# A change to a kernel

A Trainium2 kernel in raw Bass. Each change is traced through the code before it is run; then its result is given, and at the end why.

## The inputs

From the reference program:

~~~python
kernel_name = 'mk_flamingo_gated_d2_seqx_r4_9dbcd0'
~~~

The reference program's inputs, by name, type and shape:

~~~text
x: float32 [8, 512, 256]
ctx_1024: float32 [8, 512, 256]
g_xattn: float32 [2]
g_ffn: float32 [2]
L0_xattn_gamma_media: float32 [256]
L0_xattn_beta_media: float32 [256]
L0_xattn_gamma_lat: float32 [256]
L0_xattn_beta_lat: float32 [256]
L0_xattn_Wq: float32 [256, 1024]
L0_xattn_bq: float32 [1024]
L0_xattn_Wkv: float32 [256, 2048]
L0_xattn_bkv: float32 [2048]
L0_xattn_Wo: float32 [1024, 256]
L0_xattn_bo: float32 [256]
L0_ffn_Wg: float32 [256, 16]
L0_ffn_w1: float32 [16, 256, 1024]
L0_ffn_w2: float32 [16, 1024, 256]
L1_xattn_w_q: float32 [256, 256]
L1_xattn_w_k: float32 [256, 256]
L1_xattn_w_v: float32 [256, 256]
L1_xattn_w_o: float32 [256, 256]
L1_ffn_gate_w: float32 [8, 256]
L1_ffn_gate_bias: float32 [8]
L1_ffn_w1: float32 [8, 512, 256]
L1_ffn_w2: float32 [8, 256, 512]
L1_ffn_w3: float32 [8, 512, 256]
L1_ffn_sw1: float32 [512, 256]
L1_ffn_sw2: float32 [256, 512]
L1_ffn_sw3: float32 [512, 256]
~~~

## The kernel

This version passes the check below. Parts that the changes do not touch are left out, as marked.

~~~python
from contextlib import ExitStack
import numpy as np
import concourse.bass as bass
from concourse import mybir
ALU = mybir.AluOpType
ACT = mybir.ActivationFunctionType
AX = mybir.AxisListType
F32 = mybir.dt.float32
F32R = mybir.dt.float32r
I32 = mybir.dt.int32
P = 128
B, S, D = 8, 512, 256
TB = S // P
NT = B * TB
DC = D // P
# ... lines 16 to 19 left out
KV0 = 2 * S
KT0 = KV0 // P
# ... lines 22 to 35 left out
def layer0_attention(nc, t_in, K, tg, route, x1_dram, tables, qk_dram, blocks_dram):
    ident = K.ident
    with ExitStack() as ctx:
        def sb(name, shape, dt=F32):
            return ctx.enter_context(nc.sbuf_tensor("a_" + name, shape, dt))
        def sem(name):
            return ctx.enter_context(nc.semaphore("a_" + name))
        w_stage = sb("w_stage", [P, 2, 2, DC, DH0])
        wqk = [sb("wqk_hi", [P, 2, 2, DC, DH0], F32R), sb("wqk_lo", [P, 2, 2, DC, DH0], F32R)]
        wv = [sb("wv_hi", [P, DC, INNER], F32R), sb("wv_lo", [P, DC, INNER], F32R)]
        wo = [sb("wo_hi", [P, H0, D], F32R), sb("wo_lo", [P, H0, D], F32R)]
        affine = sb("affine", [P, 4, D])
        bias = sb("bias", [P, H0, 3])
        tbo = sb("tbo", [P, D])
        x_in = sb("x_in", [P, 2 * TB, D])
        y = sb("y", [P, 2 * TB, D])
        stats = sb("stats", [P, 2 * TB, 6])
        mv = sb("mv", [P, 2 * TB, 2])
        var = sb("var", [P, 2 * TB])
        rstd = sb("rstd", [P, 2 * TB])
        vtmp = sb("vtmp", [P, TB])
        consts = sb("consts", [P, 4])
        x_acc = route.x_acc
        kvT = [sb("kvT_hi", [P, DC, KV0], F32R), sb("kvT_lo", [P, DC, KV0], F32R)]
        zero = sb("zero", [P, 1024])
        blank = sb("blank", [P, RT, WIDE])
        zT = zero[:].rearrange("p (c n) -> p c n", c=DC)
        qT = [sb("qT_hi", [P, 2, S], F32R), sb("qT_lo", [P, 2, S], F32R)]
        kT = [sb("kT_hi", [P, 2, KV0], F32R), sb("kT_lo", [P, 2, KV0], F32R)]
        v = [sb("v_hi", [P, KT0, 2 * DH0], F32R), sb("v_lo", [P, KT0, 2 * DH0], F32R)]
        neg_max = sb("neg_max", [P, TB])
        row_sum = sb("row_sum", [P, 2, TB])
# ... lines 68 to 74 stand in the diff
        ps_s = ctx.enter_context(nc.psum_tensor("a_scores", [P, 2, KV0], F32))
        loaded = sem("loaded")
        lat_affine, media_affine, bias_load, wv_load, wo_load = (
            sem(name) for name in ("lat_affine", "media_affine", "bias_load", "wv_load", "wo_load"))
        cleared = sem("cleared")
        w_load = [sem("w_load_A"), sem("w_load_B")]
        w_split = sem("w_split")
        big_hi = sem("big_hi")
        wv_lo_done, wo_lo_done = sem("wv_lo_done"), sem("wo_lo_done")
        pool_step = sem("pool_step")
        set_up = sem("set_up")
        x_load = sem("x_load")
        stats_ready = sem("stats_ready")
        rstd_ready = sem("rstd_ready")
        y_ready = sem("y_ready")
        pj_full = sem("pj_full")
        pj_out = sem("pj_out")
        hi_done = sem("hi_done")
        s_full = sem("s_full")
        max_done = sem("max_done")
# ... lines 95 to 102 stand in the diff
        aggr_done = sem("aggr_done")
        acc_init = sem("acc_init")
        stored = sem("stored")
        (x_d, ctx_d, g_x, g_f, gm, bm, gl, bl, wq_d, bq_d, wkv_d, bkv_d, wo_d, bo_d) = t_in
        xv = x_d.rearrange("b (t p) d -> p b t d", p=P)
        cv = ctx_d.rearrange("b (t p) d -> p b t d", p=P)
        x1v = x1_dram.rearrange("b (t p) d -> p b t d", p=P)
        wq_v = wq_d.rearrange("(c p) (h d) -> p h c d", p=P, d=DH0)
        wk_v = wkv_d[:, 0:INNER].rearrange("(c p) (h d) -> p h c d", p=P, d=DH0)
        wv_v = wkv_d[:, INNER:].rearrange("(c p) n -> p c n", p=P)
# ... lines 113 to 118 stand in the diff
        def by_query(side, qt):
            return side[:, :, qt * P:(qt + 1) * P].rearrange("p k (a j) -> p k a j", a=4)
        def from_blocks(view):
            return view.rearrange("p (a k j) -> p k a j", a=4, k=KT0)
        def at(v4, i):
            return v4[:, bass.ds(i, 1)].rearrange("p o t d -> p (o t) d")
        FIRST = (("pro", 2), ("pro", 3), ("qk", 0), ("pro", 0), ("pro", 1), ("qk", 1), ("qk", 2))
# ... lines 126 to 142 stand in the diff
            if n == 0:
                steps = [step for step in steps if step[0] not in ("fin", "out") and step not in (("left", 3), ("right", 3))]
                steps.insert(steps.index(("qk", 2)) + 1, ("tb", 0))
            return steps
        def is_use(step):
            return step[0] in TURNS + ("qk", "v", "out", "pro", "zt", "lg", "cn", "tb") or step == ("fin", 1)
        def highs(step):
            return step[0] in TURNS + ("qk", "v", "pro") or step == ("fin", 1)
        START, HIGH_START, FIN_DONE, OUT_DONE, KEYS_DONE, TURNED, LAID = [7], [7], {}, {}, {0: 7}, {}, {}
        ROUTED = {}
        for n in range(B * H0):
            uses = [step for step in plan(n // 8, n % 8 // 2, n % 2) if is_use(step)]
            if ("qk", 2) in uses:
                KEYS_DONE[n + 1] = START[n] + max(uses.index(("qk", 1)), uses.index(("qk", 2))) + 1
            for j in range(1, 4, 2):
                if ("pro", j) in uses:
                    LAID[n, j // 2] = START[n] + uses.index(("pro", j)) + 1
            for qt in range(2, TB):
                if ("right", qt) in uses:
                    TURNED[n - (qt == 3), qt] = START[n] + uses.index(("right", qt)) + 1
            for use in (("zt", 1), ("lg", 0), ("cn", 0)):
                if use in uses:
                    ROUTED[use, n // 8 - 1] = START[n] + uses.index(use) + 1
# ... lines 166 to 181 left out
        def _(sp):
            dma = nc.sync.dma_start
            def load_x(b):
                dma(x_in[:, TB:, :], at(xv, b)).then_inc(x_load, 16)
            def load_ctx(b):
                dma(x_in[:, 0:TB, :], at(cv, b)).then_inc(x_load if b else media_affine, 16)
            def load_w(n, h, par):
                dma(w_stage[:, par, 0], at(wq_v, h)).then_inc(w_load[par], 16)
                dma(w_stage[:, par, 1], at(wk_v, h)).then_inc(w_load[par], 16)
            def load_row(i, row, sem_of):
                dma(affine[:, i], row.rearrange("(o d) -> o d", o=1).to_broadcast([P, D])).then_inc(sem_of, 16)
# ... lines 193 to 199 left out
            with nc.allow_non_contiguous_dma(reason="columns of biases, once"):
                dma(bias[:, :, 0], bq_d.rearrange("(h p) -> p h", p=P)).then_inc(bias_load, 16)
                dma(bias[:, :, 1], bkv_d[0:INNER].rearrange("(h p) -> p h", p=P)).then_inc(bias_load, 16)
                dma(bias[:, :, 2], bkv_d[INNER:].rearrange("(h p) -> p h", p=P)).then_inc(loaded, 16)
            load_w(1, 1, 1)
            dma(tbo[:], bo_d.rearrange("(o d) -> o d", o=1).to_broadcast([P, D])).then_inc(loaded, 16)
            dma(route.wg[:], route.wg_d.rearrange("(c p) e -> p c e", p=P)).then_inc(loaded, 16)
            sp.wait_ge(w_split, 1)
            load_w(2, 2, 0)
            sp.wait_ge(w_split, 2)
            load_w(3, 3, 1)
            zero_d = tables[0].rearrange("(p k r) d -> p k (r d)", p=P, r=1024 // D)
            blank_d = tables[1].rearrange("(j p t) d -> p j (t d)", p=P, t=RT)
            def clear(n):
                if n == 0:
                    sp.wait_ge(set_up, 1)
                    sp.wait_ge(K.filled, 11)
                some = zero_d[:, n * ZEROS // 8:(n + 1) * ZEROS // 8]
                if some.shape[1]:
                    dma(some, zero[:].rearrange("p (o n) -> p o n", o=1).to_broadcast([P, some.shape[1], 1024])).then_inc(cleared, 16)
                some = blank_d[:, n * NR // 8:(n + 1) * NR // 8]
                dma(some, blank[:].rearrange("p (o t) d -> p o (t d)", o=1).to_broadcast([P, some.shape[1], RT * WIDE])).then_inc(cleared, 16)
                par, c, empty = n // 4, n // 2 % 2, (32, 96)[n % 2]
                q_none = qk_dram[par, 0, c, empty:empty + 16].rearrange("r (j k) n -> r j (k n)", k=2)
# ... lines 224 to 243 stand in the diff
                    if b:
                        sp.wait_ge(pj_out, OUT_DONE[8 * b - 1])
                        dma(at(x1v, b - 1), x_acc[:, (b - 1) % 2]).then_inc(stored, 16)
                    if b < B - 1:
                        sp.wait_ge(acc_init, b + 1)
                        load_x(b + 1)
                        load_ctx(b + 1)
            for b in range(B):
                for hp in range(4):
                    step(b, hp, 0)
                    step(b, hp, 1)
            sp.wait_ge(stored, 16 * (B - 1))
            sp.wait_ge(cleared, N_CLEARED)
        @block.gpsimd
        def _(pool):
            g = nc.gpsimd
            K.fill(nc, pool)
            for i, value in enumerate((-0.5, EPS, DH0 ** -0.5, 0.0)):
                g.memset(consts[:, i:i + 1], value).then_inc(pool_step, 1)
            g.memset(flat(blank[:]), 0.0).then_inc(K.filled, 1)
            pool.wait_ge(K.filled, 10)
            g.iota(blank[:, :, D:D + 1].rearrange("p t o -> p (t o)").bitcast(I32), pattern=[[P, RT]], base=B * S,
# ... lines 266 to 298 left out
            def spread_ctx():
                pool.wait_ge(stats_ready, 2)
                g.tensor_tensor(rstd[:, 0:TB], var[:, 0:TB], const(0, [P, TB]), ALU.pow).then_inc(rstd_ready, 1)
            def normalise(b, half):
                tiles = slice(half * TB, half * TB + TB)
                every = [P, TB, D]
                gamma = affine[:, 2 * half:2 * half + 1].to_broadcast(every)
                beta = affine[:, 2 * half + 1:2 * half + 2].to_broadcast(every)
                std = rstd[:, tiles].rearrange("p (t o) -> p t o", o=1).to_broadcast(every)
                done = 8 + 6 * (b - 1) + (0 if half else 3)
                pool.wait_ge(rstd_ready, b + 2)
                g.tensor_tensor(y[:, tiles], x_in[:, tiles], mv[:, tiles, 0:1].to_broadcast(every), ALU.subtract).then_inc(scaled, 1)
                pool.wait_ge(scaled, done + 1)
                g.tensor_tensor(y[:, tiles], y[:, tiles], gamma, ALU.mult).then_inc(scaled, 1)
                pool.wait_ge(scaled, done + 2)
                g.tensor_tensor(y[:, tiles], y[:, tiles], std, ALU.mult).then_inc(scaled, 1)
                pool.wait_ge(scaled, done + 3)
                g.tensor_tensor(y[:, tiles], y[:, tiles], beta, ALU.add).then_inc(y_ready, 4)
            pool.wait_ge(pool_step, 4)
            inverse_std(0)
            split_w(0, 0, 32)
            spread_ctx()
            split_w(1, 1, 32)
# ... lines 322 to 328 stand in the diff
                if n + 2 < 8 * B:
                    split_w(n + 2, par, 32 * (4 * b + hp) + 64)
                if (hp, par) == (0, 1) and b:
                    route_inverse_std(route, pool, b - 1)
                if (hp, par) == (1, 1) and b < B - 1:
# ... lines 334 to 339 stand in the diff
                        pool.wait_ge(media_affine, 48)
                    normalise(b + 1, 2 - hp)
                if (hp, par) == (3, 1) and b:
                    if b == 1:
                        pool.wait_ge(cleared, N_CLEARED)
                    route_scatter(route, pool, b - 1)
            def pair(b, hp):
                step(b, hp, 0)
                step(b, hp, 1)
            batches(pool, pair)
        @block.scalar
        def _(act):
            a = nc.scalar.activation
            dma = nc.scalar.dma_start
            dma(tg[:, 0:2], g_x.rearrange("(o d) -> o d", o=1).to_broadcast([P, 2])).then_inc(wv_load, 16)
            dma(tg[:, 2:4], g_f.rearrange("(o d) -> o d", o=1).to_broadcast([P, 2])).then_inc(wv_load, 16)
            act.wait_ge(wv_load, 32)
            a(tg[:], tg[:], ACT.Tanh).then_inc(big_hi, 1)
            act.wait_ge(x_load, 16)
            act.wait_ge(media_affine, 48)
            act.wait_ge(lat_affine, 32)
            dma(wv_in.rearrange("p (c n) -> p c n", c=DC), wv_v).then_inc(wv_load, 16)
            def use_bank(use, u, bank, n, par, b):
                kind, j = use
                src = pj[:, bank, :]
                if not highs(use):
                    return
                if use == ("qk", 0) and n < 0:
                    act.wait_ge(set_up, 2)
                act.wait_ge(pj_full, u + 1)
                if kind == "qk":
                    i = min(j, 1)
                    a(qk_dst(0, j, 1 - par), src, ACT.Identity, bias=bias[:, (n + 1) % H0, i:i + 1]).then_inc(hi_done, 1)
                elif kind == "v":
                    a(flat(v[0][:, 2 * j:2 * j + 2, :]), src, ACT.Copy).then_inc(hi_done, 1)
                elif kind in TURNS:
                    half = TURNS.index(kind)
                    a(pT[0][:, 4 * half:4 * half + 4, j * P:(j + 1) * P], src.rearrange("p (k q) -> p k q", k=4), ACT.Copy).then_inc(hi_done, 1)
                elif kind == "pro":
                    c, half = j % 2, j // 2
                    a(kvT[0][:, c, half * S:(half + 1) * S], src, ACT.Copy).then_inc(hi_done, 1)
                else:
                    a(oT[0][:], src, ACT.Copy).then_inc(hi_done, 1)
            def staged_high(n, t):
                act.wait_ge(turned_back[t], 64 * n + 64)
# ... lines 385 to 394 stand in the diff
                use_bank(use, u, u % RING, -1, 1, 0)
                if use == ("pro", 1):
                    dma(wo_in.rearrange("p (h n) -> p h n", n=D), wo_v).then_inc(wo_load, 16)
                    act.wait_ge(wv_load, 48)
                    a(flat(wv[0][:]), wv_in, ACT.Copy).then_inc(big_hi, 1)
            def step(b, hp, par):
                n = 8 * b + 2 * hp + par
                u = START[n]
                late = None
                steps = [at for at in plan(b, hp, par) if at[0] != "tr"]
                for (kind, j), following in zip(steps, steps[1:] + [None]):
                    if kind == "scores" and following[0] not in ("fin", "scores"):
                        late = j
                        continue
                    if kind == "scores":
                        exp(n, j, par)
                    elif kind == "hi":
                        staged_high(n, j)
                    elif is_use((kind, j)):
                        use_bank((kind, j), u, u % RING, n, par, b + 1)
                        u += 1
                    if late is not None and kind != "left":
                        exp(n, late, par)
                        late = None
                    if n == 1 and (kind, j) == ("scores", 1):
# ... lines 420 to 426 stand in the diff
                step(b, hp, 1)
            batches(act, pair)
            for i, use in enumerate((("left", 3), ("right", 3), ("fin", 1))):
                use_bank(use, START[8 * B] + i, (START[8 * B] + i) % RING, 8 * B, 0, 0)
        @block.vector
        def _(dve):
            ve = nc.vector
            def lo(out, ps, hi_ap, bias_ap=None):
                if bias_ap is None:
                    return ve.tensor_tensor(out, ps, hi_ap.bitcast(F32), ALU.subtract)
                return ve.scalar_tensor_tensor(out, ps, bias_ap, hi_ap.bitcast(F32), ALU.add, ALU.subtract)
            def use_bank(use, u, k, bank, n, par, b):
                kind, j = use
                src = pj[:, bank, :]
                if highs(use):
                    dve.wait_ge(hi_done, k + 1)
                else:
                    dve.wait_ge(pj_full, u + 1)
                if kind == "qk":
                    i = min(j, 1)
                    lo(qk_dst(1, j, 1 - par), src, qk_dst(0, j, 1 - par), bias[:, (n + 1) % H0, i:i + 1]).then_inc(pj_out, 1)
                elif kind == "v":
                    lo(flat(v[1][:, 2 * j:2 * j + 2, :]), src, flat(v[0][:, 2 * j:2 * j + 2, :])).then_inc(pj_out, 1)
# ... lines 450 to 459 left out
                        dve.wait_ge(pj_out, u)
                        dve.wait_ge(acc_init, (n - 1) // 8 + 1)
                        dve.wait_ge(inv_done, n)
                    for t in range(2):
                        tile = x_acc[:, (n - 1) // 8 % 2, 2 * j + t]
                        last = ve.scalar_tensor_tensor(tile, src[:, t * D:(t + 1) * D], inv_sum[:, 1 - par, 2 * j + t:2 * j + t + 1], tile, ALU.mult, ALU.add)
                    last.then_inc(pj_out, 1)
                elif kind == "tb":
                    dve.wait_ge(loaded, 16 * N_CONST)
                    ve.tensor_tensor(tbo[:], tbo[:], src[:, 0:D], ALU.add).then_inc(pj_out, 1)
                    dve.wait_ge(pj_out, u + 1)
                    dve.wait_ge(big_hi, 1)
                    ve.tensor_scalar(tbo[:], tbo[:], tg[:, 0:1], None, ALU.mult).then_inc(set_up, 1)
                elif kind == "zt":
                    if n // 8 == 1 and j == 0:
                        dve.wait_ge(cleared, N_CLEARED)
                    ve.tensor_copy(zT[:, j], src).then_inc(pj_out, 1)
                elif kind == "lg":
                    ve.tensor_copy(flat(route.logits[:]), src[:, 0:TB * E0]).then_inc(pj_out, 1)
                elif kind == "cn":
                    ve.tensor_copy(flat(route.counts[:]), src[:, 0:2 * TB * E0]).then_inc(pj_out, 1)
                else:
                    lo(oT[1][:], src, oT[0][:]).then_inc(pj_out, 1)
# ... lines 483 to 491 stand in the diff
            def row_max(n, qt):
                dve.wait_ge(s_full, 4 * n + qt + 1)
                ve.tensor_reduce(neg_max[:, qt:qt + 1], ps_s[:, qt % 2, :], AX.X, ALU.max, negate=True).then_inc(max_done, 1)
            def invert_sums(n, par):
                dve.wait_ge(exp_done, 4 * n + 4)
                ve.reciprocal(inv_sum[:, par, :], row_sum[:, par, :]).then_inc(inv_done, 1)
            def first_statistics(half):
                done, tiles = 4 * (1 - half), slice(half * TB, half * TB + TB)
                for t in range(half * TB, half * TB + TB):
                    ve.bn_stats(stats[:, t, :], x_in[:, t, :]).then_inc(bn_done, 1)
                for i in range(TB):
                    dve.wait_ge(bn_done, done + i + 1)
                    ve.bn_aggr(mv[:, half * TB + i, :], stats[:, half * TB + i, :]).then_inc(aggr_done, 1)
                dve.wait_ge(aggr_done, done + TB)
                spread = flat(mv[:, tiles, 1:2])
                ve.tensor_scalar(var[:, tiles], spread, EPS, None, ALU.add).then_inc(stats_ready, 1)
            def statistics(b, part):
                T = 2 * TB
                if part == 0:
                    dve.wait_ge(x_load, 32 * b + 16)
                for t in ((0, 1, 2), (3, 4, 5), (6, 7))[part]:
                    if t:
# ... lines 514 to 562 left out
            def step(b, hp, par):
# ... lines 564 to 569 left out
                for kind, j in plan(b, hp, par):
# ... lines 571 to 602 left out
                    elif after == ("scores", 2):
                        if at == (0, 1) and not b:
                            dve.wait_ge(big_hi, 3)
                            ve.scalar_tensor_tensor(flat(wo[1][:]), wo_in, tg[:, 0:1], flat(wo[0][:]).bitcast(F32), ALU.mult, ALU.subtract).then_inc(wo_lo_done, 1)
# ... lines 607 to 610 left out
                        elif at == (2, 0) and b:
                            route_number(route, dve, b - 1)
                            route_choose(route, dve, b - 1)
                        elif at == (3, 0) and b:
                            route_number_rows(route, dve, b - 1)
                    elif after == ("scores", 3):
                        if at == (3, 1) and b:
                            route_locate(route, dve, b - 1)
                            route_keep(route, dve, b - 1)
            def pair(b, hp):
                step(b, hp, 0)
                step(b, hp, 1)
            batches(dve, pair)
            n, u = 8 * B, START[8 * B]
            invert_sums(n - 1, 1)
            for i, use in enumerate((("left", 3), ("right", 3), ("fin", 1), ("out", 0), ("out", 1))):
                use_bank(use, u + i, HIGH_START[n] + i, (u + i) % RING, n, 0, 0)
        @block.tensor
        def _(pe):
            t = nc.tensor
            def free_bank(u):
                if u >= RING:
                    pe.wait_ge(pj_out, u - RING + 1)
# ... lines 634 to 640 stand in the diff
                return last
            def use_bank(use, u, bank, n, par, b, hp):
                kind, j = use
                dst = pj[:, bank, :]
                if kind == "qk" and (n, int(j != 1)) in LAID:
                    pe.wait_ge(pj_out, LAID[n, int(j != 1)])
                if kind == "qk" and j == 0:
                    pe.wait_ge(w_split, n + 2)
                elif kind == "v" and j == 0:
                    pe.wait_ge(wv_lo_done, 1)
                elif kind == "tb":
                    pe.wait_ge(loaded, 16 * N_CONST)
                    pe.wait_ge(wo_load, 16)
                elif kind == "out" and j == 0:
                    pe.wait_ge(wo_lo_done, 1)
                    pe.wait_ge(pj_out, FIN_DONE[n - 1])
                elif kind == "lg":
                    pe.wait_ge(pj_out, ROUTED[("zt", 1), n // 8 - 1])
                elif kind == "pro" and j in (2, 0):
                    pe.wait_ge(y_ready, 8 * b + (4 if j == 2 else 8))
                elif kind == "left":
                    pe.wait_ge(exp_done, 4 * (n - (j == 3)) + j + 1)
                if use != ("fin", 1):
                    free_bank(u)
                if kind == "qk":
                    span = (slice(S, KV0), slice(0, S), slice(S, KV0))[j]
# ... lines 667 to 680 left out
                elif kind in TURNS:
                    for k in range(4):
                        kt = 4 * TURNS.index(kind) + k
                        last = t.transpose(dst[:, k * P:(k + 1) * P], prob[:, j, kt * P:(kt + 1) * P], ident[:])
# ... lines 685 to 712 left out
            for u, use in enumerate(FIRST):
                if use == ("qk", 0):
                    pe.wait_ge(pj_out, 2)
                elif use == ("qk", 1):
# ... lines 717 to 735 left out
            for i, use in enumerate((("left", 3), ("right", 3), ("fin", 0), ("fin", 1), ("out", 0), ("out", 1))):
# ... lines 737 to 755 left out
def normalise_and_score(nc, name, x_dram, wg_d, E, K, mv, z, x, ffn, logits):
    with ExitStack() as ctx:
        def sb(n, shape, dt=F32):
            return ctx.enter_context(nc.sbuf_tensor(name + n, shape, dt))
        def sem(n):
            return ctx.enter_context(nc.semaphore(name + n))
# ... lines 762 to 902 left out
class Route:
    def __init__(self, nc, ctx, K, tg, z, x_acc, wg_d, rows_d, route_row, route_w):
        def sb(name, shape, dt=F32):
            return ctx.enter_context(nc.sbuf_tensor("r_" + name, shape, dt))
        def sem(name):
            return ctx.enter_context(nc.semaphore("r_" + name))
        self.nc, self.K, self.tg, self.z, self.x_acc, self.wg_d, self.rows_d = nc, K, tg, z, x_acc, wg_d, rows_d
# ... lines 910 to 982 left out
def route_keep(r, dve, b):
# ... lines 984 to 993 left out
    ve.scalar_tensor_tensor(r.route_w[:, tiles], r.gate[:], r.tg[:, 2:3], r.valid[:], ALU.mult, ALU.mult).then_inc(r.step, 1)
# ... lines 995 to 1022 left out
def layer0_experts(nc, route, x1_dram, d_in, w1_d, w2_d, d_out, K):
    with ExitStack() as ctx:
        def sb(name, shape, dt=F32):
            return ctx.enter_context(nc.sbuf_tensor("e_" + name, shape, dt))
        def sem(name):
            return ctx.enter_context(nc.semaphore("e_" + name))
        def psum(name, banks):
            return ctx.enter_context(nc.psum_tensor("e_" + name, [P, banks, BANK], F32))
# ... lines 1031 to 1048 left out
        def steps(eng, step):
# ... lines 1050 to 1061 left out
        def _(sp):
# ... lines 1063 to 1083 left out
            steps(sp, step)
            sp.wait_ge(x1_stored, 16)
        @block.gpsimd
        def _(pool):
# ... lines 1088 to 1098 left out
            steps(pool, step)
# ... lines 1100 to 1104 left out
        def _(act):
# ... lines 1106 to 1136 left out
            steps(act, step)
        @block.vector
        def _(dve):
# ... lines 1140 to 1183 left out
            steps(dve, step)
            result(E0 - 1, E0 // 2 - 1, 1)
        @block.tensor
        def _(pe):
# ... lines 1188 to 1231 left out
            steps(pe, step)
# ... lines 1233 to 1239 left out
def layer1_attention(nc, x1_dram, ctx_d, wqT_d, wkT_d, wvT_d, woT_d, route_row, route_w, d_out, tg, x3_dram, result_mv, qk_dram, K):
    with ExitStack() as ctx:
        def sb(name, shape, dt=F32):
            return ctx.enter_context(nc.sbuf_tensor("c_" + name, shape, dt))
        def sem(name):
            return ctx.enter_context(nc.semaphore("c_" + name))
        prob = sb("prob", [P, KT1, 2, S])
        spare = prob[:].rearrange("p k o n -> p (k o) n")
# ... lines 1248 to 1282 left out
        staged = [sem("staged0"), sem("staged1")]
# ... lines 1284 to 1307 left out
        STAGED = {name: j for j, name in enumerate(name for name in names if name[0] in "qk")}
# ... lines 1309 to 1313 left out
        def turned(ap):
# ... lines 1315 to 1323 left out
        def _(sp):
            dma = nc.sync.dma_start
            def load_x(b):
                dma(x[:, b % 4], xv[:, b]).then_inc(x_load[b % 2], 16)
            def load_ctx(b):
                dma(c_in[:], cv[:, b]).then_inc(c_load, 16)
            def keep(kind, c, b):
# ... lines 1331 to 1336 left out
                for odd in range(2):
                    half = stage[64 * odd:64 * odd + 64, side].bitcast(F32)
                    dma(rows[odd][:, 0:4:3] if kind == "k" else rows[odd][:, 0:2], half).then_inc(staged[side], 16)
                    dma(rows[odd][:, 1] if kind == "k" else rows[odd][:, 3], half[:, 0]).then_inc(staged[side], 16)
            def set_rows(quarter, b):
# ... lines 1342 to 1344 left out
                for kind in "qk":
                    number = STAGED[kind, c, b]
                    sp.wait_ge(staged[number % 2], 64 * (number // 2) + 64)
                for kind, rows in enumerate((q_rows, k_rows)):
                    dma(rows[:, 2 * quarter:2 * quarter + 2].bitcast(F32), qk_dram[b % 2, kind, c][:, pairs]).then_inc(rows_set[quarter], 16)
            def set_max(g):
                sp.wait_ge(x_out, TURN["max", g % 4, g // 4] + 1)
                pairs = slice(2 * (g % 4), 2 * (g % 4) + 2)
                for odd in range(2):
                    for part in range(2):
                        at = 64 * odd + 32 + part
                        dma(q_rows[at:at + 1, pairs].bitcast(F32), max_rows[part][2 * odd:2 * odd + 2, g % 2].bitcast(F32)).then_inc(max_set[g % 2], 16)
            def store(b):
                sp.wait_ge(x_out, TURN["out", 1, b] + 1)
                dma(x3v[:, b], x[:, b % 4]).then_inc(stored, 16)
            load_x(0)
            load_ctx(0)
            for i, w in enumerate((wqT_d, wkT_d, wvT_d)):
                dma(w_in[:, i], w.rearrange("(c p) n -> p c n", p=P)).then_inc(w_load, 16)
            dma(wo_in, woT_d.rearrange("(c p) n -> p c n", p=P)).then_inc(w_load, 16)
# ... lines 1365 to 1413 left out
        def _(pool):
# ... lines 1415 to 1437 left out
            def prob_low(n, kt):
                pool.wait_ge(hi_act, 3 * n + kt)
                g.tensor_tensor(flat(pT[1][:, kt - 1]), flat(prob[:, kt]), flat(pT[0][:, kt - 1]).bitcast(F32), ALU.subtract).then_inc(lo_pool, 1)
# ... lines 1441 to 1468 left out
        def _(act):
# ... lines 1470 to 1475 left out
            def project_high(kind, c, b):
                name = (kind, c, b)
                number = STAGED[name]
                if number >= 2:
                    act.wait_ge(staged[number % 2], 64 * (number // 2))
# ... lines 1481 to 1500 left out
            def exp(n, kt):
# ... lines 1502 to 1506 left out
                a(flat(prob[:, kt]), flat(ps_s[:]), ACT.Exp).then_inc(exp_done, 1)
            def prob_high(n, kt):
# ... lines 1509 to 1511 left out
                a(flat(pT[0][:, kt - 1]), flat(prob[:, kt]), ACT.Copy).then_inc(hi_act, 1)
# ... lines 1513 to 1584 left out
        def _(dve):
# ... lines 1586 to 1618 left out
            def finish(i, b):
                f = 8 * b + i
                name = ("fin", i, b)
                src = turned(side(name))
# ... lines 1623 to 1630 left out
            def project_out(i, b):
# ... lines 1632 to 1634 left out
                ve.scalar_tensor_tensor(part, side(name), tg[:, 1:2], part, ALU.mult, ALU.add).then_inc(x_out, 1)
# ... lines 1636 to 1659 left out
            for kind in range(2):
                for odd in range(2):
                    dve.wait_ge(w_hi, 2 * kind + odd + 1)
                    high, low = by_column(w_qk[0], kind, odd), by_column(w_qk[1], kind, odd)
# ... lines 1664 to 1667 left out
                    lo(low, by_row(kind, odd), high).then_inc(w_lo, 1)
# ... lines 1669 to 1750 left out
        def _(pe):
# ... lines 1752 to 1766 left out
            def project(kind, c, b, some=range(DC)):
# ... lines 1768 to 1772 left out
                w, cols = "qk".index(kind), slice(c * P, (c + 1) * P)
# ... lines 1774 to 1795 left out
            def turn_sums(i, b):
                pe.wait_ge(o_copied, 8 * b + i + 1)
                dst = turned(side_bank(("fin", i, b)))
# ... lines 1799 to 1843 left out
            def first_values(n):
# ... lines 1845 to 1849 left out
                for odd in range(2):
                    last = t_.matmul(ps_v[0:VW, n % 2], window(n, 0, odd).bitcast(F32), prob[:, 0, odd], start=odd == 0, stop=False)
# ... lines 1852 to 1946 left out
NR = (TOP * B * S + E1 * (R1 - 1)) // R1
RT = R1 // P
FT1 = F1 // P
WIDE = D + 2
def layer1_gate(nc, x3_dram, result_mv, wg_d, bias_d, K, tg, z, acc, ffn, rows, weight, tile_expert):
    with ExitStack() as ctx:
        def sb(name, shape, dt=F32):
            return ctx.enter_context(nc.sbuf_tensor("g_" + name, shape, dt))
        def sem(name):
            return ctx.enter_context(nc.semaphore("g_" + name))
# ... lines 1957 to 1994 left out
        def _(dve):
# ... lines 1996 to 2016 left out
            for c, hot in enumerate((one, two)):
# ... lines 2018 to 2020 left out
                then(ve.tensor_scalar(kept, total[:], tg[:, 3:4], None, ALU.mult))
# ... lines 2022 to 2038 left out
class SharedWeights:
    def __init__(self, nc, ctx, shared):
        def sem(name):
            return ctx.enter_context(nc.semaphore("m_" + name))
# ... lines 2043 to 2047 left out
def layer1_experts(nc, K, w1_d, w3_d, w2_d, ffn, z, acc, rows, weight, tile_expert, tg, rows_in, out_dram):
    with ExitStack() as ctx:
        def sb(name, shape, dt=F32):
            return ctx.enter_context(nc.sbuf_tensor("m_" + name, shape, dt))
        def sem(name):
            return ctx.enter_context(nc.semaphore("m_" + name))
# ... lines 2054 to 2098 left out
        def _(sp):
            dma = nc.sync.dma_start
            def load(slot, j, src):
                dma(w_in[:, slot, j].rearrange("p (c f) -> p c f", c=src.shape[1]), src).then_inc((w2_load if j == 2 else w_load)[slot], 16)
            def expert(j):
                return sp.value_load(tile_expert[0:1, j:j + 1], min_val=0, max_val=E1 - 1)
            def load_rows(n):
# ... lines 2106 to 2108 left out
                dma(row_in[:, j % SIDES].rearrange("p t d -> p (t d)"), in_v[:, j]).then_inc(row_load[n % 2], 16)
            def keep(n):
                sp.wait_ge(o_out, n + 1)
                dma(out_v[:, n], acc[:, tokens(n)]).then_inc(kept, 16)
# ... lines 2113 to 2125 left out
            for j in range(NA, NS):
                dma(out_v[:, j], acc[:, RT * j:RT * j + RT]).then_inc(kept, 16)
# ... lines 2128 to 2151 left out
            for j in range(NA, NS):
                dma(acc[:, RT * j:RT * j + RT], out_v[:, j]).then_inc(back, 16)
        @block.gpsimd
        def _(pool):
            def low(m, j):
                pool.wait_ge(w_hi, high(m, j))
                nc.gpsimd.tensor_tensor(w[1][:, m % 2, j], w_in[:, m % 2, j], w[0][:, m % 2, j].bitcast(F32), ALU.subtract).then_inc(w_lo, 1)
# ... lines 2159 to 2178 left out
            for n, count in enumerate((5, 5, 6, 5, 5, 6)):
# ... lines 2180 to 2184 left out
                if n in (3, 4):
                    low(1, n - 3)
            for n in range(NA, FIRST):
                low(number(n + 1), 0)
                low(number(n + 1), 1)
# ... lines 2190 to 2245 left out
        def _(dve):
# ... lines 2247 to 2263 left out
            def result(n):
# ... lines 2265 to 2272 left out
                else:
                    both = flat(acc[:, tokens(n)])
                    ve.scalar_tensor_tensor(both, flat(ps_o[:, n % 2]), tg[:, 3:4], both, ALU.mult, ALU.add).then_inc(o_out, 1)
# ... lines 2276 to 2359 left out
class Constants:
    def __init__(self, nc, ctx):
        def sb(name, shape, dt=F32):
            return ctx.enter_context(nc.sbuf_tensor("k_" + name, shape, dt))
# ... lines 2364 to 2366 left out
        self.before = sb("before", [P, P])
# ... lines 2368 to 2382 left out
        g.affine_select(out=self.before[:], in_=self.before[:], compare_op=ALU.is_gt, fill=0.0, base=0,
                        pattern=[[1, P]], channel_multiplier=-1).then_inc(step, 1)
        g.tensor_copy(self.iota[:], self.iota_i[:]).then_inc(step, 1)
        pool.wait_ge(step, 8)
        g.tensor_copy(self.ident_r[:], self.ident[:]).then_inc(step, 1)
def flamingo(nc, t_in, out):
    with ExitStack() as ctx:
        def dram(name, shape):
            return nc.dram_tensor(name, shape, F32).ap()
        K = Constants(nc, ctx)
        tg = ctx.enter_context(nc.sbuf_tensor("tg", [P, 4], F32))
        x1, x3 = dram("x1_dram", (B, S, D)), dram("x3_dram", (B, S, D))
        rows0_in, rows0_out = dram("rows0_in_dram", (E0 * C0, D)), dram("rows0_out_dram", (E0 * C0, D))
        rows1_in = dram("rows1_in_dram", (NR * R1, WIDE))
        qk = dram("qk_dram", (2, 2, DC, P, 4, S))
        result_mv = ctx.enter_context(nc.sbuf_tensor("result_mv", [P, NT, 2], F32))
        with ExitStack() as routed:
            route_row = routed.enter_context(nc.sbuf_tensor("route_row", [P, NT], I32))
            route_w = routed.enter_context(nc.sbuf_tensor("route_w", [P, NT], F32))
            with ExitStack() as routing:
                x_acc = routing.enter_context(nc.sbuf_tensor("x_acc", [P, 2, TB, D], F32))
                z = routing.enter_context(nc.sbuf_tensor("z0", [P, TB, D], F32))
                route = Route(nc, routing, K, tg, z, x_acc, t_in["L0_ffn_Wg"], rows0_in, route_row, route_w)
# ... lines 2406 to 2412 stand in the diff
        rows = ctx.enter_context(nc.sbuf_tensor("rows", [P, TOP, NT], I32))
        weight = ctx.enter_context(nc.sbuf_tensor("weight", [P, NT], F32))
        tile_expert = ctx.enter_context(nc.sbuf_tensor("tile_expert", [P, NR], I32))
        with ExitStack() as normalised:
            z = normalised.enter_context(nc.sbuf_tensor("z", [P, NT, WIDE], F32))
            acc = normalised.enter_context(nc.sbuf_tensor("acc", [P, NT, D], F32))
            ffn = SharedWeights(nc, normalised, (t_in["L1_ffn_sw1"], t_in["L1_ffn_sw3"], t_in["L1_ffn_sw2"]))
            layer1_gate(nc, x3, result_mv, t_in["L1_ffn_gate_w"], t_in["L1_ffn_gate_bias"], K, tg, z, acc, ffn, rows, weight, tile_expert)
            layer1_experts(nc, K, t_in["L1_ffn_w1"], t_in["L1_ffn_w3"], t_in["L1_ffn_w2"],
                           ffn, z, acc, rows, weight, tile_expert, tg, rows1_in, out)
def kernel(**inputs):
    import concourse.bacc as bacc
    from concourse.bass_utils import run_bass_kernel_spmd
    arrays = {k: np.asarray(v) for k, v in inputs.items()}
    for name in arrays:
        if name.startswith(("L1_xattn_w", "L1_ffn_w", "L1_ffn_sw")) or name == "L1_ffn_gate_w":
            arrays[name] = arrays[name].swapaxes(-1, -2)
    arrays = {k: np.ascontiguousarray(v) for k, v in arrays.items()}
    nc = bacc.Bacc("TRN2", target_bir_lowering=False, num_devices=1)
    t_in = {k: nc.dram_tensor(k + "_in", v.shape, mybir.dt.from_np(v.dtype), kind="ExternalInput").ap() for k, v in arrays.items()}
    out = nc.dram_tensor("out", (B, S, D), F32, kind="ExternalOutput").ap()
    flamingo(nc, t_in, out)
    r = run_bass_kernel_spmd(nc, [{k + "_in": v for k, v in arrays.items()}], core_ids=[0])
    return r.results[0]["out"]
~~~

## The check

Each version is built for the chip and then run in the instruction-level simulator with its race detector on. The run must end, and the outputs must be finite and agree with the reference within bounds. A version can fail by a data race, a semaphore race, a deadlock, NaN or inf, wrong values, a read of memory that it has not written, or a refusal by the build. The simulator fills memory that was never written with NaN and refuses most reads of bytes that still belong to an earlier tile.

## Change 1, to the kernel above

~~~diff
--- before.py
+++ after.py
@@ -68,7 +68,7 @@
         inv_sum = sb("inv_sum", [P, 2, TB])
         prob = sb("prob", [P, TB, KV0])
         turned = sb("turned", [P, KV0])
-        staged = [turned[:], prob[:, 1, :]]
+        staged = [turned[:], prob[:, 1, :], prob[:, 2, :]]
         pT = [sb("pT_hi", [P, KT0, S], F32R), sb("pT_lo", [P, KT0, S], F32R)]
         oT = [sb("oT_hi", [P, S], F32R), sb("oT_lo", [P, S], F32R)]
         pj = ctx.enter_context(nc.psum_tensor("a_pj", [P, RING, BANK], F32))
@@ -95,8 +95,8 @@
         exp_done = sem("exp_done")
         inv_done = sem("inv_done")
         block_turned = sem("block_turned")
-        turned_out = sem("turned_out")
-        turned_back = [sem("turned_back_0"), sem("turned_back_1")]
+        turned_out = [sem("turned_out_even"), sem("turned_out_odd")]
+        turned_back = [sem("turned_back_" + str(t)) for t in range(3)]
         turned_hi, turned_lo = sem("turned_hi"), sem("turned_lo")
         scaled = sem("scaled")
         bn_done = sem("bn_done")
@@ -113,6 +113,7 @@
         wo_v = wo_d.rearrange("(h p) n -> p h n", p=DH0)
         N_CONST = 3
         TURNS = ("left", "right")
+        TILES = 3
         wv_in, wo_in = x_acc[:].rearrange("p a t d -> p (a t d)"), flat(y[:])
         ZEROS = tables[0].shape[0] * D // (P * 1024)
         N_CLEARED = 16 * sum(1 for n in range(8) if (n + 1) * ZEROS // 8 > n * ZEROS // 8) + 16 * 8 * 3
@@ -126,17 +127,17 @@
         def plan(b, hp, par):
             n = 8 * b + 2 * hp + par
             if par == 0:
-                steps = "scores0 turn3 qk0 qk1 scores1 tr0 fin0 tr1 scores2 fin1 hi0 scores3 qk2 v0 v1 hi1 v2 out0 turn2 v3 out1"
+                steps = "scores0 turn3 qk0 qk1 scores1 tr0 fin0 tr1 scores2 tr2 fin1 scores3 qk2 v0 hi0 v1 v2 hi1 out0 v3 out1 hi2"
             elif hp == 1 and b:
-                steps = "scores0 turn3 qk0 zt0 scores1 tr0 fin0 tr1 scores2 fin1 hi0 zt1 scores3 lg0 qk1 qk2 out0 turn2 hi1 out1"
+                steps = "scores0 turn3 qk0 zt0 zt1 scores1 tr0 fin0 tr1 scores2 tr2 fin1 scores3 lg0 qk1 qk2 hi0 out0 hi1 out1 hi2"
             elif hp == 2 and b:
-                steps = "scores0 turn3 qk0 scores1 tr0 fin0 tr1 scores2 fin1 hi0 cn0 scores3 qk1 qk2 out0 turn2 hi1 out1"
+                steps = "scores0 turn3 qk0 scores1 tr0 fin0 tr1 scores2 tr2 fin1 cn0 scores3 qk1 qk2 hi0 out0 hi1 out1 hi2"
             elif hp < 3:
-                steps = "scores0 turn3 qk0 scores1 tr0 fin0 tr1 scores2 fin1 hi0 scores3 qk1 qk2 out0 turn2 hi1 out1"
+                steps = "scores0 turn3 qk0 scores1 tr0 fin0 tr1 scores2 tr2 fin1 scores3 qk1 qk2 hi0 out0 hi1 out1 hi2"
             elif b < B - 1:
-                steps = "scores0 turn3 pro2 scores1 pro3 scores2 pro0 tr0 fin0 tr1 scores3 fin1 qk0 pro1 hi0 qk2 out0 qk1 turn2 hi1 out1"
+                steps = "scores0 turn3 pro2 scores1 pro3 scores2 pro0 tr0 fin0 tr1 scores3 tr2 fin1 qk0 pro1 qk2 out0 hi0 qk1 hi1 out1 hi2"
             else:
-                steps = "scores0 turn3 scores1 tr0 fin0 tr1 scores2 fin1 hi0 scores3 out0 turn2 hi1 out1"
+                steps = "scores0 turn3 scores1 tr0 fin0 tr1 scores2 tr2 fin1 scores3 hi0 out0 hi1 out1 hi2"
             for qt in "23":
                 steps = steps.replace("turn" + qt, "left" + qt + " right" + qt)
             steps = [(step[:-1], int(step[-1])) for step in steps.split()]
@@ -224,20 +225,25 @@
                 dma(q_none, zero[0:16].rearrange("p (o n) -> p o n", o=1).to_broadcast([16, 2, 1024])).then_inc(cleared, 16)
                 k_ones = qk_dram[par, 1, c, empty:empty + 16].rearrange("r j (k n) -> r (j k) n", n=P)
                 dma(k_ones, K.ones[0:16].rearrange("p (o n) -> p o n", o=1).to_broadcast([16, 16, P])).then_inc(cleared, 16)
+            def write_blocks(n, t):
+                sp.wait_ge(block_turned, TILES * n + t + 1)
+                dma(blocks_dram[t], turned[:] if t == 0 else prob[:, 0, :]).then_inc(turned_out[t % 2], 16)
             def regroup(n, t):
-                sp.wait_ge(block_turned, 2 * n + t + 1)
-                dma(blocks_dram[t], turned[:] if t == 0 else prob[:, 0, :]).then_inc(turned_out, 16)
-                sp.wait_ge(turned_out, 32 * n + 16 * t + 16)
+                sp.wait_ge(turned_out[t % 2], 16 * n + 16 if t == 1 else 16 * (2 * n + t // 2 + 1))
                 rows = blocks_dram[t].rearrange("(a i) (c f) -> c i a f", a=4, c=4)
                 for c in range(4):
                     dma(staged[t][32 * c:32 * c + 32].rearrange("i (a f) -> i a f", a=4), rows[c]).then_inc(turned_back[t], 16)
             def step(b, hp, par):
                 n, h = 8 * b + 2 * hp + par, (2 * hp + par + 4) % H0
+                write_blocks(n, 0)
+                write_blocks(n, 1)
                 regroup(n, 0)
+                regroup(n, 1)
+                write_blocks(n, 2)
+                regroup(n, 2)
                 if n + 4 < 8 * B:
                     sp.wait_ge(w_split, n + 3)
                     load_w(n + 4, h, par)
-                regroup(n, 1)
                 if b == 0:
                     clear(n)
                 if (hp, par) == (0, 1):
@@ -322,7 +328,7 @@
             pool.wait_ge(big_hi, 2)
             g.tensor_tensor(flat(wv[1][:]), wv_in, flat(wv[0][:]).bitcast(F32), ALU.subtract).then_inc(wv_lo_done, 1)
             def low(n, t):
-                pool.wait_ge(turned_hi, 2 * n + t + 1)
+                pool.wait_ge(turned_hi, TILES * n + t + 1)
                 g.tensor_tensor(by_query(pT[1], t), from_blocks(staged[t]), by_query(pT[0], t).bitcast(F32), ALU.subtract).then_inc(turned_lo, 1)
             def step(b, hp, par):
                 n = 8 * b + 2 * hp + par
@@ -334,6 +340,7 @@
                     inverse_std(b + 1)
                 low(n, 0)
                 low(n, 1)
+                low(n, 2)
                 if b < B - 1 and (hp, par) in ((1, 1), (2, 1)):
                     if b == 0 and hp == 1:
                         pool.wait_ge(lat_affine, 32)
@@ -385,10 +392,10 @@
                 a(by_query(pT[0], t), from_blocks(staged[t]), ACT.Copy).then_inc(turned_hi, 1)
             def exp(n, qt, par):
                 act.wait_ge(max_done, 4 * n + qt + 1)
-                if n and qt >= 2:
+                if n and qt >= TILES:
                     act.wait_ge(pj_full, TURNED[n - 1, qt])
-                elif n and qt == 1:
-                    act.wait_ge(turned_lo, 2 * n)
+                elif n and qt:
+                    act.wait_ge(turned_lo, TILES * (n - 1) + qt + 1)
                 a(prob[:, qt, :], ps_s[:, qt % 2, :], ACT.Exp, bias=neg_max[:, qt:qt + 1],
                   accum_out=row_sum[:, par, qt:qt + 1]).then_inc(exp_done, 1)
             for u, use in enumerate(FIRST):
@@ -420,7 +427,7 @@
                         act.wait_ge(big_hi, 1)
                         act.wait_ge(wo_load, 16)
                         a(flat(wo[0][:]), wo_in, ACT.Identity, scale=tg[:, 0:1]).then_inc(big_hi, 1)
-                    if b and (hp, par) == (2, 0) and (kind, j) == ("right", 2):
+                    if b and (hp, par) == (2, 0) and (kind, j) == ("v", 2):
                         route_exponentials(route, act, b - 1)
             def pair(b, hp):
                 step(b, hp, 0)
@@ -483,9 +490,11 @@
             def turn_blocks(n, t):
                 dve.wait_ge(exp_done, 4 * n + t + 1)
                 if t == 0 and n:
-                    dve.wait_ge(turned_lo, 2 * n - 1)
+                    dve.wait_ge(turned_lo, TILES * (n - 1) + 1)
                 elif t == 1:
-                    dve.wait_ge(block_turned, 2 * n + 1)
+                    dve.wait_ge(block_turned, TILES * n + 1)
+                elif t == 2:
+                    dve.wait_ge(turned_out[1], 16 * n + 16)
                 out = turned[:] if t == 0 else prob[:, 0, :]
                 ve.transpose(out.rearrange("p (c k j) -> p k c j", c=4, k=KT0),
                              prob[:, t, :].rearrange("p (k c j) -> p k c j", k=KT0, c=4)).then_inc(block_turned, 1)
@@ -634,7 +643,7 @@
             def finish(n, par, bank, part):
                 if part == 0:
                     pe.wait_ge(pj_out, TURNED[n, 3])
-                    pe.wait_ge(turned_lo, 2 * n + 2)
+                    pe.wait_ge(turned_lo, TILES * n + TILES)
                 for kt in range(4 * part, 4 * part + 4):
                     d = slice(par * DH0, (par + 1) * DH0)
                     last = mm3(t, pj[:, bank, :], v[0][:, kt, d], v[1][:, kt, d], pT[0][:, kt, :], pT[1][:, kt, :], kt == 0, kt == KT0 - 1)
@@ -2406,7 +2415,7 @@
                 layer0_attention(nc, tuple(t_in[n] for n in (
                     "x", "ctx_1024", "g_xattn", "g_ffn", "L0_xattn_gamma_media", "L0_xattn_beta_media", "L0_xattn_gamma_lat",
                     "L0_xattn_beta_lat", "L0_xattn_Wq", "L0_xattn_bq", "L0_xattn_Wkv", "L0_xattn_bkv", "L0_xattn_Wo", "L0_xattn_bo")),
-                    K, tg, route, x1, (rows0_in, rows1_in), qk, dram("blocks_dram", (2, P, KV0)))
+                    K, tg, route, x1, (rows0_in, rows1_in), qk, dram("blocks_dram", (3, P, KV0)))
                 layer0_experts(nc, route, x1, rows0_in, t_in["L0_ffn_w1"], t_in["L0_ffn_w2"], rows0_out, K)
             layer1_attention(nc, x1, t_in["ctx_1024"], t_in["L1_xattn_w_q"], t_in["L1_xattn_w_k"], t_in["L1_xattn_w_v"],
                              t_in["L1_xattn_w_o"], route_row, route_w, rows0_out, tg, x3, result_mv, qk, K)
~~~

### Trace

1. The diff, hunk by hunk.
 - `staged` gains `prob[:, 2, :]`.
 - `turned_out` becomes an even/odd pair, and `turned_back` becomes three semaphores.
 - `TILES = 3`.
 - `plan` drops `turn2` (left2/right2), adds `tr2` and `hi2`, and moves `hi0`, `hi1` and `zt1`.
 - sync splits `regroup` into `write_blocks` and `regroup`, and moves `load_w` after all three tiles.
 - pool: `low` counts by 3, and `low(n, 2)` is added.
 - ACT: the `exp` waits change, and the `route_exponentials` trigger becomes `("v", 2)`.
 - DVE: the `turn_blocks` waits change.
 - PE: the `finish` count changes.
 - `blocks_dram` becomes (3, P, KV0).

2. Operands and names. `prob[:, 2, :]` is [128, 1024] F32, the same shape as `prob[:, 1, :]`. `by_query(pT, 2)` takes columns 256..383 of 512. `from_blocks` splits 1024 into 4·8·32. The DVE transpose of 32×32 blocks runs from one `prob` row into another. `blocks_dram[2]` exists. SBUF does not grow, and two semaphores are added. Nothing here is illegal.

3. Can `turned_out` be met by the wrong DMA? Odd: one DMA per n, waited at `16 * n + 16`. Even: t=0 and t=2 both increment it. For n=0 the waits are 16 and 32; for n=5 they are 176 and 192; for n=63 they are 2032 and 2048. `write_blocks(n, 2)` is issued only after `regroup(n, 0)` has waited for t=0, and `write_blocks(n+1, 0)` only after `regroup(n, 2)` has waited for t=2. Two DMAs never fly together on the even semaphore, so the Trainium skill's warning about partial counts from two DMAs on one semaphore is met.

4. `prob[:, 0]` is now used three times per n: exp output, t=1 output and t=2 output. t=1 waits `block_turned >= 3n+1`, so t=0 has read the exp data. t=2 waits `turned_out[1] >= 16n+16`, so the t=1 DMA has read the bytes. Then does `exp(n+1, 0)`, which has no wait of its own here, overwrite bytes the t=2 DMA still reads? `hi2` is the last step of every plan, and its `staged_high(n, 2)` waits `turned_back[2] >= 64n+64`. Those DMAs are issued after sync waited `turned_out[0] >= 16(2n+2)`. ACT reaches the next `scores0` after that wait, so the read is finished.

5. `prob[:, 2]`: `exp(n, 2)` writes it, `tr2` reads it, `regroup(n, 2)` writes it, and ACT and pool read it.
 - `tr2` waits `exp_done >= 4n+3`.
 - The regroup follows `block_turned >= 3n+3`.
 - `low(n, 2)` waits `turned_hi >= 3n+3`.
 - `exp(n+1, 2)` waits `turned_lo >= 3n+3`, since `TILES * (n - 1) + qt + 1` with n+1 and qt=2 gives 3n+3. For n=1 that is 3, exactly the three lows of n=0.
 - `exp(n+1, 1)` gets 3n+2, so `prob[:, 1]` is covered as well.
 - `prob[:, 3]` keeps `TURNED[n-1, 3]`, which the table still fills from `right3`. `TURNED[., 2]` is no longer filled and, in the printed lines, no longer read, because `qt >= TILES` leaves only 3.

6. `turned`: `tr0` for n waits `turned_lo >= 3(n-1)+1`, which is `low(n-1, 0)`. The DMA out of `turned` finished before the regroup DMA was issued.
 DRAM rows: `write_blocks(n+1, t)` needs `block_turned >= 3(n+1)+t+1`. For t=0 that transpose followed `turned_lo`; for t=1 and 2 it followed `exp(n+1, t)`, which waited `low(n, t)`. Each low lies behind `turned_back[t]`, so the reads of `blocks_dram[t]` are over.

7. `pT`: does `hi0` overwrite columns that `finish(n-1)` still reads? `hi0` follows `fin1` in all six plans, and ACT's `use_bank(("fin", 1))` waits `pj_full`, the end of the matmuls. `finish` waits `TILES * n + TILES`, that is, all three lows of its n, and left3/right3 through `TURNED[n, 3]`. Columns 256..383, formerly written by turn2, now arrive through ACT and pool under that same wait.

8. Ring of banks. `fin0` and `fin1` share one u, so no use may stand between them. The strings have "fin0 tr1 scores2 tr2 fin1" and "fin0 tr1 scores3 tr2 fin1": none does. START, LAID, KEYS_DONE and ROUTED derive from `plan`. `KEYS_DONE` needs qk1 beside qk2, and every plan with qk2 has both. For n=0 the `tb` insertion after `("qk", 2)` still finds its index.

9. ACT's `late` logic on the new strings. "scores3 hi0" in the last plan defers `exp(n, 3)` until after `staged_high(n, 0)`. Can that block? `hi0` needs `regroup(n, 0)`, which needs tr0 and tr1, and also exp 0 and 1, all issued earlier. With n=0, scores2 is followed by scores3 once tr is filtered and fin removed, so exp 2 is immediate; scores3 waits for `qk2` and then runs. In the pro plan scores2 is late until `pro0`, ahead of DVE's `tr2`. No exp is lost.

10. Cycles over DMA. Sync order: write 0, write 1, regroup 0, regroup 1, write 2, regroup 2. `tr2` on DVE waits for write 1, which needs only tr1. Write 2 needs tr2. `hi0` and `hi1` need nothing of tr2; `hi2` needs tr2, which DVE issues before its `fin1`. `exp(n, 2)`, which tr2 awaits, precedes ACT's `fin1`. Pool's lows follow in order, and `fin0` of n+1 awaits them while DVE holds nothing they need. `load_w(n + 4)` now comes after regroup 2; it feeds a split two steps later, and `split_w(n + 2)` uses an earlier load. No cycle appears.

11. Moved route work. `zt1` now sits directly after `zt0`. PE's zt lines and the producer of z are left out; DVE's zt copy to `zT[:, 1]` follows the `cleared` wait taken at j=0, and `lg` waits `ROUTED[("zt", 1), ...]`, recomputed. `route_exponentials` fires at `("v", 2)` in (2,0), which every par-0 plan contains. `route_choose` stands after scores2 on DVE, before v2, so nothing printed makes ACT wait on later DVE work. What `route_exponentials` itself waits for is not printed. The DVE dispatch lines 571 to 602 are also not printed; they receive `("tr", 2)`, whose kind they already handle.

12. Tail. n=63 uses the last plan with `hi2`, then ACT, DVE and PE run left3, right3, fin. `finish` waits `turned_lo >= 192`, and 64·3 = 192 lows are issued. `turned_back` totals end at 4096 on each semaphore and are met.

13. Weighing. Every printed wait agrees with its counts, and no fault was found. The riskiest new access is the reuse of `prob[:, 0]` as t=2 output while the t=1 DMA reads it; `dve.wait_ge(turned_out[1], 16 * n + 16)` closes it. What remains is the unprinted dispatch and route waits. The forecast is that the version passes.

Verdict before the run: it passes the check (chance of passing: 86 in 100).

### Result

The version passed the check. It also gave the right result on a Trainium2 chip.

## Why change 1 passed

A near version failed with a semaphore race:

~~~text
SemaphoreRace: SP (I-78) waits for semaphore $132 a_turned_out >= 16, which can be met by SP (I-74) (incremented it to 16) and also by SP (I-76) (incremented it to 32): on hardware the wait may pass after either.
~~~

From that version to this one:

~~~diff
--- before.py
+++ after.py
@@ -96,5 +96,5 @@
         inv_done = sem("inv_done")
         block_turned = sem("block_turned")
-        turned_out = sem("turned_out")
+        turned_out = [sem("turned_out_even"), sem("turned_out_odd")]
         turned_back = [sem("turned_back_" + str(t)) for t in range(3)]
         turned_hi, turned_lo = sem("turned_hi"), sem("turned_lo")
@@ -228,7 +228,7 @@
             def write_blocks(n, t):
                 sp.wait_ge(block_turned, TILES * n + t + 1)
-                dma(blocks_dram[t], turned[:] if t == 0 else prob[:, 0, :]).then_inc(turned_out, 16)
+                dma(blocks_dram[t], turned[:] if t == 0 else prob[:, 0, :]).then_inc(turned_out[t % 2], 16)
             def regroup(n, t):
-                sp.wait_ge(turned_out, 16 * (TILES * n + t + 1))
+                sp.wait_ge(turned_out[t % 2], 16 * n + 16 if t == 1 else 16 * (2 * n + t // 2 + 1))
                 rows = blocks_dram[t].rearrange("(a i) (c f) -> c i a f", a=4, c=4)
                 for c in range(4):
@@ -428,5 +428,5 @@
                         act.wait_ge(wo_load, 16)
                         a(flat(wo[0][:]), wo_in, ACT.Identity, scale=tg[:, 0:1]).then_inc(big_hi, 1)
-                    if b and (hp, par) == (2, 0) and (kind, j) == ("right", 3):
+                    if b and (hp, par) == (2, 0) and (kind, j) == ("v", 2):
                         route_exponentials(route, act, b - 1)
             def pair(b, hp):
@@ -495,5 +495,5 @@
                     dve.wait_ge(block_turned, TILES * n + 1)
                 elif t == 2:
-                    dve.wait_ge(turned_out, 16 * (TILES * n + 2))
+                    dve.wait_ge(turned_out[1], 16 * n + 16)
                 out = turned[:] if t == 0 else prob[:, 0, :]
                 ve.transpose(out.rearrange("p (c k j) -> p k c j", c=4, k=KT0),
~~~

The place where it could most easily have broken is the completion count of the block stores. `step` on SP now issues `write_blocks(n, 0)` and `write_blocks(n, 1)` before either `regroup` waits, so two DMAs are in flight together.

In the near version both add 16 to the one `turned_out`. The message shows it: SP (I-78) waits for 16, which I-74 or I-76 can meet. These are likely the t=0 and t=1 stores of n=0. The DMA page gives the chip's side: increments from two DMAs in flight mix, so a count of 16 may stand while the first store is still partly out. `regroup(n, 0)` would then read `blocks_dram[0]` too early.

The line that keeps it right is `.then_inc(turned_out[t % 2], 16)`. Odd carries t=1 alone, waited at `16 * n + 16`. Even carries t=0 and t=2, at 32n+16 and 32n+32. `write_blocks(n, 2)` stands after the wait for t=0, and the next t=0 after the wait for t=2, so each semaphore has one store in flight.

The old kernel's single `turned_out` was safe because each `regroup` waited for its own store before the next was issued. The rule comes from both the message and the DMA page. DVE's t=2 wait, on `turned_out[1]`, names the t=1 store alone.

The trace in hindsight. Step 3 decided it: it counted the odd and the even semaphore apart and showed that t=0 and t=2 never fly together, though it did not name the overlap of t=0 and t=1 that the split is for; its values 176 and 192 for n=5 and 2032 and 2048 for n=63 recount correctly. Step 4 covers the DVE wait, which the near version took on the shared semaphore; the message does not name that wait. Steps 5, 6 and 12 recount: 3n+3, 3(n-1)+1, 192 and 4096.

Steps 10 and 11 rest partly on left-out lines: the DVE dispatch, the zt lines on PE and the waits inside `route_exponentials`. The pass settles these doubts for the simulator, and the correct chip result agrees.

To carry over. When a change issues a second DMA before the wait for the first, check that the second's increment, where a wait on the same semaphore does not count it, is ordered after that wait or after the increments that the wait counts, and recount each wait per semaphore.
